# Pacing of the Pool engine's indirect row gathers in the edge walk, with a small SBUF scratch row for it

A Trainium2 kernel in raw Bass, reviewed for correctness before it was run.

## The reference

~~~python
import numpy as np
import jax
import jax.numpy as jnp
def _softmax(x, axis=-1):
    return jax.nn.softmax(x, axis=axis)
def _gelu(x):
    return jax.nn.gelu(x, approximate=True)
def _silu(x):
    return jax.nn.silu(x)
def _sigmoid(x):
    return jax.nn.sigmoid(x)
def _layernorm(x, axis=-1, eps=1e-05):
    m = jnp.mean(x, axis=axis, keepdims=True)
    v = jnp.var(x, axis=axis, keepdims=True)
    return (x - m) / jnp.sqrt(v + eps)
def _scatter_add(tgt, idx, src, axis=0):
    return tgt.at[idx].add(src)
def _segment_sum(src, seg, n):
    return jax.ops.segment_sum(src, seg, n)
kernel_name = 'mk_gnn_ffn_d1_gnn_r8_ab3d14'
def setup_inputs(seed: int=0):
    np.random.seed(seed)
    _w = jnp.asarray
    def _rec_inputs():
        import jax
        import jax.numpy as jnp
        _gk = jax.random.key(seed)
        x = -0.0003713 + 1 * jax.random.normal(jax.random.fold_in(_gk, 1), (12500, 256), jnp.float32)
        _s = jax.random.randint(jax.random.fold_in(_gk, 2), (100000,), 0, 12500, jnp.int32)
        _d = jax.random.randint(jax.random.fold_in(_gk, 3), (100000,), 0, 12500, jnp.int32)
        _loop = jnp.arange(12500, dtype=jnp.int32)
        src = jnp.concatenate([_s, _d, _loop])
        dst = jnp.concatenate([_d, _s, _loop])
        _o = jnp.argsort(dst, stable=True)
        src = src[_o]
        dst = dst[_o]
        return (x, src, dst)
    x, src, dst = _rec_inputs()
    def _L0_gnn_setup():
        import jax, jax.numpy as jnp
        import numpy as np
        N, F_IN, H, C = (6250, 256, 4, 64)
        E = 100000
        NEG_SLOPE = 0.2
        LN_EPS = 1e-05
        key = jax.random.key(seed)
        ks = jax.random.split(key, 8)
        x = jax.random.normal(ks[0], (N, F_IN), dtype=jnp.float32)
        edge_index = jax.random.randint(ks[1], (2, E), 0, N, dtype=jnp.int32)
        W = jax.random.normal(ks[2], (F_IN, H * C), dtype=jnp.float32) * (1.0 / np.sqrt(F_IN))
        att_src = jax.random.normal(ks[3], (H, C), dtype=jnp.float32) * (1.0 / np.sqrt(C))
        att_dst = jax.random.normal(ks[4], (H, C), dtype=jnp.float32) * (1.0 / np.sqrt(C))
        bias = jnp.zeros((H * C,), dtype=jnp.float32)
        ln_gamma = jnp.ones((H * C,), dtype=jnp.float32)
        ln_beta = jnp.zeros((H * C,), dtype=jnp.float32)
        return {'x': x, 'edge_index': edge_index, 'W': W, 'att_src': att_src, 'att_dst': att_dst, 'bias': bias, 'ln_gamma': ln_gamma, 'ln_beta': ln_beta}
    _L0_gnn_all = _L0_gnn_setup()
    _L0_gnn_in = {k: v for k, v in _L0_gnn_all.items() if k in ('W', 'att_src', 'att_dst', 'bias', 'ln_gamma', 'ln_beta')}
    del _L0_gnn_all
    def _L0_ffn_setup():
        import math
        import jax, jax.numpy as jnp
        import numpy as np
        CAPACITY_FACTOR = 1.25
        TOP_K = 2
        LN_EPS = 1e-05
        def _layer_norm(x, gamma, beta):
            mu = jnp.mean(x, axis=-1, keepdims=True)
            var = jnp.var(x, axis=-1, keepdims=True)
            return (x - mu) * jax.lax.rsqrt(var + LN_EPS) * gamma + beta
        key = jax.random.key(seed)
        ks = jax.random.split(key, 4)
        B, S, D, F, E = (8, 512, 256, 512, 8)
        x = jax.random.normal(ks[0], (B, S, D), dtype=jnp.float32)
        Wr = jax.random.normal(ks[1], (D, E), dtype=jnp.float32) / np.sqrt(D)
        br = jnp.zeros((E,), jnp.float32)
        W1 = jax.random.normal(ks[2], (E, D, F), dtype=jnp.float32) / np.sqrt(D)
        b1 = jnp.zeros((E, F), jnp.float32)
        W2 = jax.random.normal(ks[3], (E, F, D), dtype=jnp.float32) / np.sqrt(F)
        b2 = jnp.zeros((E, D), jnp.float32)
        gamma = jnp.ones((D,), jnp.float32)
        beta = jnp.zeros((D,), jnp.float32)
        return {'x': x, 'Wr': Wr, 'br': br, 'W1': W1, 'b1': b1, 'W2': W2, 'b2': b2, 'gamma': gamma, 'beta': beta}
    _L0_ffn_all = _L0_ffn_setup()
    _L0_ffn_in = {k: v for k, v in _L0_ffn_all.items() if k in ('Wr', 'br', 'W1', 'b1', 'W2', 'b2', 'gamma', 'beta')}
    del _L0_ffn_all
    return {'x': x, 'src': src, 'dst': dst, 'L0_gnn_W': _L0_gnn_in['W'], 'L0_gnn_att_src': _L0_gnn_in['att_src'], 'L0_gnn_att_dst': _L0_gnn_in['att_dst'], 'L0_gnn_bias': _L0_gnn_in['bias'], 'L0_gnn_ln_gamma': _L0_gnn_in['ln_gamma'], 'L0_gnn_ln_beta': _L0_gnn_in['ln_beta'], 'L0_ffn_Wr': _L0_ffn_in['Wr'], 'L0_ffn_br': _L0_ffn_in['br'], 'L0_ffn_W1': _L0_ffn_in['W1'], 'L0_ffn_b1': _L0_ffn_in['b1'], 'L0_ffn_W2': _L0_ffn_in['W2'], 'L0_ffn_b2': _L0_ffn_in['b2'], 'L0_ffn_gamma': _L0_ffn_in['gamma'], 'L0_ffn_beta': _L0_ffn_in['beta']}
def reference(x, src, dst, L0_gnn_W, L0_gnn_att_src, L0_gnn_att_dst, L0_gnn_bias, L0_gnn_ln_gamma, L0_gnn_ln_beta, L0_ffn_Wr, L0_ffn_br, L0_ffn_W1, L0_ffn_b1, L0_ffn_W2, L0_ffn_b2, L0_ffn_gamma, L0_ffn_beta):
    import jax
    import jax.numpy as jnp
    def _L0_gnn_ref(x, edge_index, W, att_src, att_dst, bias, ln_gamma, ln_beta):
        import jax, jax.numpy as jnp
        import numpy as np
        N, F_IN, H, C = (6250, 256, 4, 64)
        E = 100000
        NEG_SLOPE = 0.2
        LN_EPS = 1e-05
        n = x.shape[0]
        loops = jnp.arange(n, dtype=edge_index.dtype)
        src = jnp.concatenate([edge_index[0], loops])
        dst = jnp.concatenate([edge_index[1], loops])
        h = (x @ W).reshape(n, H, C)
        a_src = jnp.einsum('nhc,hc->nh', h, att_src)
        a_dst = jnp.einsum('nhc,hc->nh', h, att_dst)
        alpha = a_src[src] + a_dst[dst]
        alpha = jax.nn.leaky_relu(alpha, NEG_SLOPE)
        amax = jax.ops.segment_max(alpha, dst, num_segments=n)
        alpha = jnp.exp(alpha - amax[dst])
        asum = jax.ops.segment_sum(alpha, dst, num_segments=n)
        alpha = alpha / (asum[dst] + 1e-16)
        msg = alpha[:, :, None] * h[src]
        out = jax.ops.segment_sum(msg, dst, num_segments=n)
        out = out.reshape(n, H * C) + bias
        mu = out.mean(axis=-1, keepdims=True)
        var = out.var(axis=-1, keepdims=True)
        out = (out - mu) * jax.lax.rsqrt(var + LN_EPS) * ln_gamma + ln_beta
        return jax.nn.relu(out)
    def _L0_ffn_ref(x, Wr, br, W1, b1, W2, b2, gamma, beta):
        import math
        import jax, jax.numpy as jnp
        import numpy as np
        CAPACITY_FACTOR = 1.25
        TOP_K = 2
        LN_EPS = 1e-05
        def _layer_norm(x, gamma, beta):
            mu = jnp.mean(x, axis=-1, keepdims=True)
            var = jnp.var(x, axis=-1, keepdims=True)
            return (x - mu) * jax.lax.rsqrt(var + LN_EPS) * gamma + beta
        B, S, D = x.shape
        E = Wr.shape[1]
        N = B * S
        K = TOP_K
        logits = jnp.mean(x, axis=1) @ Wr + br
        routing_weights = jax.nn.softmax(logits, axis=-1)
        capacity = float(math.ceil(N * CAPACITY_FACTOR / E))
        expected_loads = routing_weights.sum(axis=0) * (N / B)
        scale = jnp.where(expected_loads > capacity, capacity / expected_loads, 1.0)
        routing_weights = jax.nn.softmax(routing_weights * scale, axis=-1)
        rw_tok = jnp.broadcast_to(routing_weights[:, None, :], (B, S, E)).reshape(N, E)
        top_w, top_i = jax.lax.top_k(rw_tok, K)
        top_w = jax.nn.softmax(top_w, axis=-1)
        xf = x.reshape(N, D)
        h = jax.nn.gelu(jnp.einsum('nd,edf->enf', xf, W1) + b1[:, None, :], approximate=False)
        y = jnp.einsum('enf,efd->end', h, W2) + b2[:, None, :]
        w_dense = jnp.zeros((N, E), x.dtype).at[jnp.arange(N)[:, None], top_i].add(top_w)
        out = jnp.einsum('ne,end->nd', w_dense, y).reshape(B, S, D)
        out = _layer_norm(out + x, gamma, beta)
        return out
    edge_index = jnp.stack([src, dst])
    x = x + _L0_gnn_ref(_layernorm(x, axis=-1), edge_index, L0_gnn_W, L0_gnn_att_src, L0_gnn_att_dst, L0_gnn_bias, L0_gnn_ln_gamma, L0_gnn_ln_beta)
    x = x + _L0_ffn_ref(_layernorm(x, axis=-1)[None], L0_ffn_Wr, L0_ffn_br, L0_ffn_W1, L0_ffn_b1, L0_ffn_W2, L0_ffn_b2, L0_ffn_gamma, L0_ffn_beta)[0]
    return x
_drawn_inputs = setup_inputs
def setup_inputs(seed=0):
    import zlib
    import numpy as np
    out = dict(_drawn_inputs(seed))
    spreads = {'L0_gnn_bias': (0.0, 0.1),
     'L0_gnn_ln_gamma': (1.0, 0.2),
     'L0_gnn_ln_beta': (0.0, 0.1),
     'L0_ffn_br': (0.0, 0.8),
     'L0_ffn_b1': (0.0, 0.406),
     'L0_ffn_b2': (0.0, 0.277),
     'L0_ffn_gamma': (1.0, 0.2),
     'L0_ffn_beta': (0.0, 0.1)}
    factors = {}
    for name, (base, spread) in spreads.items():
        noise = np.random.default_rng([zlib.crc32(name.encode()), seed]).standard_normal(out[name].shape)
        drawn = base * np.exp(spread * noise) if base else spread * noise
        out[name] = jnp.asarray(drawn.astype(out[name].dtype))
    for name, factor in factors.items():
        out[name] = (out[name] * factor).astype(out[name].dtype)
    return out
~~~

## The kernel before

This version passed the check below.

Parts that the change does not touch are left out, as marked.

~~~python
from contextlib import ExitStack
import math
import concourse.bass as bass
from concourse import mybir
F32 = mybir.dt.float32
BF16 = mybir.dt.bfloat16
I32 = mybir.dt.int32
U32 = mybir.dt.uint32
ALU = mybir.AluOpType
ACT = mybir.ActivationFunctionType
X = mybir.AxisListType.X
P = 128
TILES = 14
EARLY = 10
ACT_TILES = 4
CHUNK = TILES * P
WALK = 6
RING = 4
ROWS_RING = 4
PAIR_RING = 4
NEG_SLOPE, LN_EPS, DEN_EPS = 0.2, 1e-5, 1e-16
ROOT_SEED = 1597463007.0
BIG = 1e30
CAPACITY_FACTOR = 1.25
GROUP = 512
def sizes(N, E):
    chunks = -(-E // CHUNK)
    steps = chunks + N // P + 1
    steps = -(-(steps - 3) // (RING * WALK)) * RING * WALK + 3
    blocks = -(-(N + P) // (2 * P)) * 2
    groups = -(-N // GROUP)
    return chunks, steps, blocks, groups
class At:
    def __init__(self, k, mul, off):
        self.k, self.mul, self.off = k, mul, off
    def number(self, lead=0):
        return self.k * self.mul + (self.off + lead)
    def slot(self, lead=0, ring=None):
        return (self.off + lead) % (ring or self.mul)
    def landed(self, dmas, lead=0, ring=None):
        ring = ring or self.mul
        return self.k * (16 * dmas * (self.mul // ring)) + 16 * dmas * ((self.off + lead) // ring + 1)
class Ticks:
    def __init__(self, sem, names, back):
        self.sem, self.names, self.back, self.at = sem, names.split(), back, 0
        assert len(set(self.names)) == len(self.names)
    def mark(self, name, ins):
        assert self.names[self.at % len(self.names)] == name, (name, self.names[self.at % len(self.names)])
        self.at += 1
        ins.then_inc(self.sem, 1)
    def value(self, name, at, lead=0):
        n = len(self.names)
        return at.k * (n * at.mul) + ((at.off + lead + self.back) * n + self.names.index(name) + 1)
    def wait(self, eng, name, at, lead=0):
        eng.wait_ge(self.sem, self.value(name, at, lead))
    def skip(self, eng, names, at):
        i = self.names.index(names[0])
        assert self.names[i:i + len(names)] == list(names) and self.at % len(self.names) == i
        eng.wait_ge(self.sem, self.value(names[0], at) - 1)
        eng.sem_inc(self.sem, len(names))
        self.at += len(names)
    def credit(self, eng, ahead=(), rounds=0):
        full = self.back - (rounds or bool(ahead))
        self.at = self.names.index(ahead[0]) if ahead else 0
        eng.sem_inc(self.sem, len(self.names) * full + self.at)
    def rest(self, eng, ahead, then=None):
        n, a = self.names.index(then[0]) if then else len(self.names), self.at
        assert self.names[a - len(ahead):a] == list(ahead)
        if a < n:
            eng.wait_ge(self.sem, len(self.names) * (self.back - 1) + a)
            eng.sem_inc(self.sem, n - a)
        self.at = n if then else 0
def build(nc, x, src_t, dst, W, att_src, att_dst, g_bias, g_gamma, g_beta, Wr, br, W1, b1, W2, b2,
          f_gamma, f_beta, out, N, E):
    D = x.shape[1]
    H, C = att_src.shape
    NE, _, F = W1.shape
    KD, KF = D // P, F // P
    chunks, STEPS, BLOCKS, GROUPS = sizes(N, E)
    HC1 = H * (C + 1)
    ONE, AS, AD = HC1, HC1 + 1, HC1 + 1 + H
    TW = AD + H
    R5 = 1 + H
    SR = R5 * TILES
    SHIFT, HAS = HC1, HC1 + H
    AW = HAS + 1
    SCHED = 256
    assert STEPS + 8 <= SCHED and SR <= P and D == H * C
    QB = GROUP // P
    PAIRS = BLOCKS // 2
    PAIR = 2 * P
    LOADED = PAIRS // PAIR_RING * PAIR_RING + 3
    SCHED_AT = (3 * PAIR_RING, 9 * PAIR_RING, 11 * PAIR_RING)
    assert PAIRS >= 12 * PAIR_RING and LOADED * 2 <= BLOCKS + ROWS_RING - 1
    QL = -(-(N - (GROUPS - 1) * GROUP) // P)
    XO_ROWS = (GROUPS + 1) * GROUP
    with ExitStack() as ctx:
        def sb(name, shape, dt=F32):
            return ctx.enter_context(nc.sbuf_tensor(name, shape, dt))
        def sem(name):
            return ctx.enter_context(nc.semaphore(name))
        bank = [ctx.enter_context(nc.psum_tensor(f"bank{i}", [P, 512], F32)) for i in range(8)]
        table = nc.dram_tensor("table", [BLOCKS * P, TW], F32, kind="Internal").ap()
        x_mid = nc.dram_tensor("x_mid", [XO_ROWS, D], F32, kind="Internal").ap()
        ident = sb("ident", [P, P])
        ident_b = sb("ident_b", [P, P], BF16)
        iota_col = sb("iota_col", [P, 1])
        ones = sb("ones", [P, P])
        eps = sb("eps", [P, 1])
        zeros = sb("zeros", [P, D])
        g_aff = sb("g_aff", [P, 3, D])
        f_aff = sb("f_aff", [P, 2, D])
        wx = sb("wx", [P, KD, D + 2 * H])
        att = sb("att", [P, 2, D])
        st1 = sb("st1", [P, PAIR_RING, 2, 6])
        mv1 = sb("mv1", [P, PAIR_RING, 2, 2])
        y1 = sb("y1", [P, PAIR_RING, 2, 2])
        first = sb("first", [1, 257], I32)
        gap = sb("gap", [1, 256], I32)
        lows = sb("lows", [1, 3, 256])
        s_both = sb("s_both", [P, 2, 256])
        s_cmp = sb("s_cmp", [P, 256])
        s_col = sb("s_col", [P, 2, 4])
        s_out = sb("s_out", [P, 2, 2])
        s_diag = sb("s_diag", [P, 2, 2, P])
        step_tab = sb("step_tab", [1, 2, SCHED], I32)
        w_tab = sb("w_tab", [P, SCHED])
        tot_i = sb("tot_i", [1, 2], I32)
        spare = sb("spare", [1, TILES], I32)
        idx = [sb(f"idx{i}", [P, TILES], I32) for i in range(RING)]
        dst_s = sb("dst_s", [SR, 2, P], I32)
        dst_b = sb("dst_b", [P, 2, CHUNK], I32)
        tab_w = sb("tab_w", [P, RING, TW])
        x_w = sb("x_w", [P, RING, D])
        rows = sb("rows", [P, RING, TILES, TW])
        msg = sb("msg", [P, 2, TILES, HC1])
        oh = sb("oh", [P, 2, TILES, P])
        oh_b = sb("oh_b", [P, TILES, P], BF16)
        ohT = sb("ohT", [P, 2, TILES, P], BF16)
        wcur = sb("wcur", [P, 2, 2])
        node = sb("node", [P, 2])
        sel = sb("sel", [P, RING])
        mask = sb("mask", [P, RING])
        newseg = sb("newseg", [SR, 2, P + 1])
        pen = sb("pen", [SR, 2, P])
        asrc = sb("asrc", [P, SR])
        runmax = sb("runmax", [SR, P])
        lastmax = sb("lastmax", [SR, P])
        last_p = sb("last_p", [P, TILES, 3, R5], BF16)
        last_r = sb("last_r", [P, TILES, R5])
        node_v = sb("node_v", [P, TILES, R5])
        nohas = sb("nohas", [P, TILES])
        mtile = sb("mtile", [P, TILES, H])
        mnode = sb("mnode", [P, H])
        zn = sb("zn", [P, H])
        adsh = sb("adsh", [P, RING, 2 * H])
        adsh_p = sb("adsh_p", [P, 3, 2 * H], BF16)
        adsh_r = sb("adsh_r", [P, 2 * H])
        edge_v = sb("edge_v", [P, TILES, 2 * H])
        ze = sb("ze", [P, TILES, H])
        le = sb("le", [P, TILES, H])
        we = sb("we", [P, TILES, H])
        acc = sb("acc", [P, AW])
        carry = sb("carry", [1, AW])
        r_t = sb("r_t", [1, 1])
        r_m = sb("r_m", [1, 2, H])
        r_d = sb("r_d", [1, 2 * H])
        r_f = sb("r_f", [1, 2 * H])
        r_c = sb("r_c", [1, HC1])
        zs = sb("zs", [P, H])
        ws = sb("ws", [P, H])
        num = sb("num", [P, HC1])
        rden = sb("rden", [P, H])
        o = sb("o", [P, D])
        st2 = sb("st2", [P, 6])
        mv2 = sb("mv2", [P, 2])
        ln2 = sb("ln2", [P, 4])
        m_lhs = sb("m_lhs", [P, 2])
        x_o = sb("x_o", [P, 2, D + 2])
        zrow = sb("zrow", [1, D + 1])
        zcol = sb("zcol", [P, KD])
        wr_sb = sb("wr_sb", [P, KD, NE])
        rt = sb("rt", [1, 16, NE])
        top_i = sb("top_i", [1, NE], U32)
        top_ii = sb("top_ii", [1, NE], I32)
        wtop = sb("wtop", [P, 2])
        b1_sb = sb("b1_sb", [P, 2, KF])
        b2_sb = sb("b2_sb", [P, 2, D])
        b2_w = sb("b2_w", [P, D])
        fst = sb("fst", [P, QB, 6])
        fmv = sb("fmv", [P, QB, 2])
        ft = sb("ft", [P, QB])
        fv = sb("fv", [P, QB])
        fh = sb("fh", [P, QB])
        fq = sb("fq", [P, QB])
        flat_msg = msg[:, :, :, :].rearrange("p a t c -> p (a t c)")
        flat_rows = rows[:, :, :, :].rearrange("p a t c -> p (a t c)")
        def part(flat, at, *shape):
            names = "abcd"[:len(shape)]
            assert at + math.prod(shape) <= flat.shape[1]
            return flat[:, at:at + math.prod(shape)].rearrange(
                f"p ({' '.join(names)}) -> p {' '.join(names)}", **dict(zip(names, shape)))
        n_in, n_row, n_xT = PAIR_RING * 2 * D, PAIR_RING * 2 * TW, 4 * KD * P
        x_in = part(flat_msg, 0, PAIR_RING, 2, D)
        row_out = part(flat_msg, n_in, PAIR_RING, 2, TW)
        xT = part(flat_msg, n_in + n_row, 2, 2, KD, P)
        w_att = part(flat_msg, n_in + n_row + n_xT, KD, 2, D)
        hT = part(flat_msg, 0, 2 * KF, GROUP)
        fxn = part(flat_msg, 2 * TILES * HC1 - 2 * QB * D, 2, QB, D)
        assert 2 * TILES * HC1 - 2 * QB * D >= max(TILES * HC1, 2 * KF * GROUP)
        slot_size, n_w = TILES * TW, 2 * KD * F
        fx = part(flat_rows, 0, 3, QB, D)
        w1_sb = part(flat_rows, slot_size, 2, KD, F)
        w2_sb = part(flat_rows, slot_size + n_w, 2, KF, D)
        fo = part(flat_rows, slot_size + 2 * n_w, 2, QB, D)
        fxT = part(flat_rows, 3 * slot_size, 2, KD, GROUP)
        assert 3 * QB * D <= slot_size and slot_size + 2 * n_w + 2 * QB * D <= 3 * slot_size
        s_w = sem("s_w")
        s_att = sem("s_att")
        s_aff = sem("s_aff")
        s_x = [sem(f"s_x{i}") for i in range(PAIR_RING)]
        s_tab = [sem(f"s_tab{i}") for i in range(PAIR_RING)]
        s_pad = sem("s_pad")
        s_sched = sem("s_sched")
        s_first_idx = sem("s_first_idx")
        s_idx = [sem(f"s_idx{i}") for i in range(RING)]
        s_dst = [sem(f"s_dst{i}") for i in range(2)]
        s_rows = [sem(f"s_rows{i}") for i in range(RING)]
        s_win = [sem(f"s_win{i}") for i in range(RING)]
        s_mid = sem("s_mid")
        s_fwr = sem("s_fwr")
        s_fw1 = [sem(f"s_fw1_{i}") for i in range(2)]
        s_fb1 = sem("s_fb1")
        s_fw2 = sem("s_fw2")
        s_fx = [sem(f"s_fx{i}") for i in range(3)]
        s_stored = sem("s_stored")
        s_const = sem("s_const")
        s_pool = sem("s_pool")
        s_setup = sem("s_setup")
        s_once = sem("s_once")
        s_exp = sem("s_exp")
        s_nested = sem("s_nested")
        s_granted = sem("s_granted")
        s_dve_held = sem("s_dve_held")
        s_sp_held = sem("s_sp_held")
        p1_pe = Ticks(sem("p1_pe"), "T* R0 R1", 4)
        p1_dve = Ticks(sem("p1_dve"), "xT* stats* mv*", 4)
        p1_act = Ticks(sem("p1_act"), "row0 lg0 row1 lg1 ln* rstd*", 4)
        MSGS = [f"msg{i}" for i in range((TILES - ACT_TILES) // 2)]
        dve2 = Ticks(sem("dve2"), """
            EDGE_V self_z ZE self_l LE SEL* D MASK* DMIN LAST_HI* LAST_R* LAST_MID* LAST_LO* msg0 msg1 msg2 msg3 r_t msg4
            wcur^ r_sc newseg^ r_mn node^ r_d1 r_d pen^ NODE_V* RUNMAX^ NOHAS* LASTMAX^ MTILE* ohT0^ MNODE* AD* MAXSELF* ohT^ ZN*
            accshift SHIFT* mergedshift HI* self_d REST* MID* merged0 merged1 LO* merged2 merged3 num0 num1 num2 num3 den rden
            biased0 biased1 biased2 biased3 st mv gam normed xmid st_m mv_m""", 6)
        FIRST_ROW = 6
        act2 = Ticks(sem("act2"), """oh_b* we we_act carry msgs0 asrc^ msgs rexp acc carried oh* wself ln2 y2 lhs ln1 y1""", 6)
        pe2 = Ticks(sem("pe2"), "nodemax* agg lT^ lastT^ turned^ expand* half router carry", 6)
        sp2 = Ticks(sem("sp2"), "stored", 6)
        fin = At(0, 1, 0)
        fin_act = Ticks(sem("fin_act"), "ln2 y2 lhs", 0)
        ROOT = "v vh seed sq0 t0 r0 sq1 t1 r1 sq2 t2 rstd".split()
        DVE3_A = ["st", "mv"] + ROOT + ["xn", "xT"]
        ROOT2 = [n + "'" for n in ROOT]
        HID = [f"h{i}" for i in range(2 * KF)]
        dve3 = Ticks(sem("dve3"), " ".join(DVE3_A) + " res b2 st2 mv2 " + " ".join(ROOT2) + " gam normed out", 2)
        act3 = Ticks(sem("act3"), " ".join(HID), 2)
        pe3 = Ticks(sem("pe3"), " ".join(HID) + " half xT out", 2)
        sp3 = Ticks(sem("sp3"), "stored", 3)
        psX = [bank[i][:, :].rearrange("p (b k n) -> p b k n", b=2, k=KD) for i in (0, 1)]
        psH = [bank[i][:, 0:D + 2 * H] for i in (2, 3, 6, 7)]
        psW = bank[4][:, 0:D + 2 * H]
        psS = bank[5]
        psT, psR, psM = bank[0][0:SR, 0:P], bank[0][:, P:P + SR], bank[0][:, P + SR:P + 4 * SR]
        psO = [bank[i][:, :].bitcast(BF16)[:, 0:TILES // 2 * P] for i in (1, 2)]
        psE = bank[3][:, 0:3 * 2 * H * TILES]
        psA = bank[4][:, 0:HC1]
        psC, psZ = bank[5][0:1, 0:AW], bank[7][0:1, 0:D + 1]
        psV = bank[6][:, 0:TILES * H].rearrange("p (t h) -> p t h", h=H)
        psF = [bank[i][:, :] for i in (0, 1)]
        psU = [bank[i][:, :] for i in (2, 3, 4, 5)]
        psY = [bank[i][:, :].rearrange("p (q d) -> p q d", d=D) for i in (6, 7)]
        N_ATT = 3
        N_WX = N_ATT + 1
        N_LOWS = N_WX + 9
        N_DIAG = N_LOWS + 1 + 2 * 9 + 4
        N_SETUP = N_DIAG + 2
        N_MEAN = N_SETUP + 1 + 2
        N_EXP = [N_MEAN + 4, N_MEAN + 13, N_MEAN + 20]
        N_TOP = N_EXP[2] + 3
        N_EXPERT = N_TOP + 5
        WTOP = 9
# ... lines 292 to 356 left out
                c = sp.value_load(step_tab[0:1, 1, bass.ds(at.number(5), 1)], min_val=0, max_val=chunks - 1)
                sp.dma_start(idx[slot][:, :], src_t[bass.ds(c * P, P), :]).then_inc(s_idx[slot], 16)
            def load_dst(slot, c):
                sp.dma_start(dst_s[:, slot, :], dst.rearrange("(t o e) -> t o e", o=1, e=P)
                             [bass.ds(c * TILES, TILES), :, :].to_broadcast([TILES, R5, P])).then_inc(s_dst[slot], 16)
                sp.dma_start(dst_b[:, slot, :], dst.rearrange("(a e) -> a e", e=CHUNK)
                             [bass.ds(c, 1), :].to_broadcast([P, CHUNK])).then_inc(s_dst[slot], 16)
            def load_window(at, lead):
                slot = at.slot(lead)
                w = sp.value_load(step_tab[0:1, 0, bass.ds(at.number(lead), 1)], min_val=0, max_val=N)
                sp.dma_start(tab_w[:, slot, :], table[bass.ds(w, P), :]).then_inc(s_win[slot], 16)
                sp.dma_start(x_w[:, slot, :], x[bass.ds(w, P), :]).then_inc(s_win[slot], 16)
            def step(at, lo, hi):
                before, prev, own, ahead, far = among(lo, hi)
                if ahead:
                    sp.wait_ge(s_rows[at.slot(1)], at.landed(TILES, 1))
                    hold(sp, s_sp_held)
                    load_edges(at)
                if far:
                    dve2.wait(sp, "ohT^", at)
                    hold(sp, s_sp_held)
                    load_dst(at.slot(0, 2), sp.value_load(step_tab[0:1, 1, bass.ds(at.number(4), 1)],
                                                          min_val=0, max_val=chunks - 1))
                if prev and at.off > 1:
                    sp.wait_ge(s_mid, at.k * (16 * RING) + 16 * (at.off - 1))
                    hold(sp, s_sp_held)
                sp2.skip(sp, ["stored"], at)
                if prev:
                    dve2.wait(sp, "xmid", at)
                    hold(sp, s_sp_held)
                    w = sp.value_load(step_tab[0:1, 0, bass.ds(at.number(-1), 1)], min_val=0, max_val=N)
                    sp.dma_start(x_mid[bass.ds(w, P), :], x_o[:, at.slot(-1, 2), 0:D]).then_inc(s_mid, 16)
                    if ahead:
                        load_window(at, 3)
            sp2.credit(sp, rounds=2)
            pairs(0, PAIRS // PAIR_RING * PAIR_RING)
            for at in each_pair(PAIRS // PAIR_RING * PAIR_RING, PAIRS):
                pair(at, False)
            total = steps_to_run(sp)
            for j in range(2):
                load_dst(j, sp.value_load(step_tab[0:1, 1, j:j + 1], min_val=0, max_val=chunks - 1))
            for j in range(PAIR_RING):
                sp.wait_ge(s_tab[j], 16 * (len(range(j, PAIRS, PAIR_RING)) + 1))
                sp.wait_ge(s_x[j], 16 * len(range(j, LOADED, PAIR_RING)))
            sp.wait_ge(s_pad, 16 * (len(pads) - PAIR_RING))
            for j in range(RING):
                load_window(At(0, RING, 0), j)
            walk(sp, total, step)
            last, over_last = behind(total)
            def load_group(at, lead):
                sp.dma_start(fx[:, at.slot(lead), :, :],
                             x_mid[bass.ds(at.number(lead) * GROUP, GROUP), :].rearrange("(q p) d -> p q d", p=P))\
                  .then_inc(s_fx[at.slot(lead)], 16)
            dve2.wait(sp, MSGS[-1], last, -2)
            hold(sp, s_sp_held)
            act2.wait(sp, "msgs", last, -2)
            hold(sp, s_sp_held)
            load_group(At(0, 3, 0), 0)
            load_group(At(0, 3, 0), 1)
            step(last, -2, 0)
            step(over_last, -2, -1)
            for slot in range(RING):
                for sem_, n in ((s_idx, (total + (RING + RING - 1 - slot)) // RING * 16),
                                (s_win, (total + (2 + RING - 1 - slot)) // RING * 32)):
                    sp.wait_ge(sem_[slot], n)
                    hold(sp, s_sp_held)
            for slot in range(2):
                sp.wait_ge(s_dst[slot], (total + (2 + 2 - slot)) // 2 * 32)
                hold(sp, s_sp_held)
            sp.wait_ge(s_setup, N_TOP)
            picked = [sp.value_load(top_ii[0:1, i:i + 1], min_val=0, max_val=NE - 1) for i in range(2)]
            for i, e in enumerate(picked):
                sp.dma_start(w1_sb[:, i, :, :],
                             W1[bass.ds(e, 1), :, :].rearrange("o (k p) f -> p (o k) f", p=P)).then_inc(s_fw1[i], 16)
                sp.dma_start(b1_sb[:, i, :], b1[bass.ds(e, 1), :].rearrange("o (k p) -> p (o k)", p=P),
                             allow_slow_non_contiguous=True).then_inc(s_fb1, 16)
            for i, e in enumerate(picked):
                sp.dma_start(w2_sb[:, i, :, :],
                             W2[bass.ds(e, 1), :, :].rearrange("o (k p) f -> p (o k) f", p=P)).then_inc(s_fw2, 16)
                sp.dma_start(b2_sb[:, i, :], b2[bass.ds(e, 1), :].to_broadcast([P, D])).then_inc(s_fw2, 16)
            sp.wait_ge(s_mid, total * 16)
            hold(sp, s_sp_held)
            sp3.credit(sp)
            with sp.Fori(0, (GROUPS - 1) // 6) as k:
                for j in range(6):
                    at3, at2 = At(k * 2, 3, j), At(k * 3, 2, j)
                    dve3.wait(sp, "out", at2, -1)
                    hold(sp, s_sp_held)
                    load_group(at3, 2)
                    dve3.wait(sp, "out", at2)
                    hold(sp, s_sp_held)
                    sp.dma_start(out[bass.ds(at2.number() * GROUP, GROUP), :].rearrange("(q p) d -> p q d", p=P),
                                 fo[:, at2.slot(), :, :]).then_inc(s_stored, 16)
                    sp.wait_ge(s_stored, at2.k * 32 + 16 * (j + 1))
                    hold(sp, s_sp_held)
                    sp3.skip(sp, ["stored"], at2)
            last = At(0, 2, GROUPS - 1)
            dve3.wait(sp, "out", last)
            hold(sp, s_sp_held)
            tail = [(r, min(P, N - r)) for r in range((GROUPS - 1) * GROUP, N, P)]
            for q, (r, n) in enumerate(tail):
                sp.dma_start(out[r:r + n, :], fo[0:n, last.slot(), q, :]).then_inc(s_stored, 16)
            sp.wait_ge(s_stored, 16 * (GROUPS - 1 + len(tail)))
            for j in range(3):
                sp.wait_ge(s_fx[j], 16 * len([g for g in range(GROUPS + 1) if g % 3 == j]))
        @block.gpsimd
        def _(pool):
            pool.iota(iota_col[:, :], [[0, 1]], base=0, channel_multiplier=1,
                      allow_small_or_imprecise_dtypes=True).then_inc(s_const, 1)
            pool.memset(ones[:, :], 1.0).then_inc(s_const, 1)
            pool.memset(eps[:, :], LN_EPS).then_inc(s_const, 1)
            pool.memset(zeros[:, :], 0.0).then_inc(s_const, 1)
            pool.memset(ident[:, :], 0.0).then_inc(s_const, 1)
            pool.wait_ge(s_const, 5)
            pool.affine_select(out=ident[:, :], in_=ident[:, :], compare_op=ALU.not_equal, fill=1.0, base=0,
                               pattern=[[-1, P]], channel_multiplier=1).then_inc(s_const, 1)
            pool.memset(row_out[:, :, :, :], 1.0).then_inc(s_pool, 1)
            pool.memset(newseg[:, :, :], 1.0).then_inc(s_pool, 1)
            pool.memset(acc[:, :], 1.0).then_inc(s_pool, 1)
            pool.memset(carry[:, :], 0.0).then_inc(s_pool, 1)
            pool.memset(mask[:, :], 0.0).then_inc(s_pool, 1)
            pool.memset(x_o[:, :, :], 0.0).then_inc(s_pool, 1)
            total = steps_to_run(pool)
            for j in range(RING):
                c = pool.value_load(step_tab[0:1, 1, j:j + 1], min_val=0, max_val=chunks - 1)
                pool.dma_start(idx[j][:, :], src_t[bass.ds(c * P, P), :]).then_inc(s_first_idx, 16)
            pool.wait_ge(s_first_idx, 16 * RING)
            for j in range(RING):
                pool.sem_inc(s_idx[j], 16)
            for j in range(PAIR_RING):
                pool.wait_ge(s_tab[j], 16 * (len(range(j, PAIRS, PAIR_RING)) + 1))
            def gather(at, lo, hi):
                slot = at.slot(1)
                if not among(lo, hi)[3]:
                    return
                pool.wait_ge(s_idx[slot], at.landed(1, 1))
                hold(pool, s_granted)
                act2.wait(pool, "msgs", at, -3)
                hold(pool, s_granted)
                dve2.wait(pool, MSGS[-1], at, -3)
                hold(pool, s_granted)
                pe2.wait(pool, "expand*", at, -3)
                hold(pool, s_granted)
                for t in range(TILES):
                    if t == FIRST_ROW:
                        pe2.wait(pool, "lT^", at, -2)
                        hold(pool, s_granted)
                    pool.indirect_dma_start(rows[:, slot, t, :], None, table,
                                            bass.IndirectOffsetOnAxis(ap=idx[slot][:, t:t + 1], axis=0),
                                            bounds_check=None, oob_is_err=False).then_inc(s_rows[slot], 16)
            walk(pool, total, gather)
            last = behind(total)[0]
            act2.wait(pool, "msgs", last, -3)
            hold(pool, s_granted)
            dve2.wait(pool, MSGS[-1], last, -3)
            hold(pool, s_granted)
            for t in range(TILES):
                pool.dma_start(spare[0:1, t:t + 1], src_t[0:1, t:t + 1]).then_inc(s_rows[RING - 1], 16)
        @block.tensor
        def _(pe):
            pe.wait_ge(s_const, 6)
            pe.wait_ge(s_w, 16)
            for k in range(KD):
                pe.matmul(psW[:, 0:D], ones[:, :], wx[:, k, 0:D], start=(k == 0), stop=(k == KD - 1))
            p1_pe.credit(pe, ahead=["T*"])
            def transpose_pair(at, lead):
                pe.wait_ge(s_x[at.slot(lead)], at.landed(1, lead))
                p1_dve.wait(pe, "xT*", at, lead - 3)
                for b in range(2):
                    for k in range(KD):
                        mm = pe.transpose(psX[(at.off + lead) % 2][:, b, k, :],
                                          x_in[:, at.slot(lead), b, k * P:(k + 1) * P], ident[:, :])
                p1_pe.mark("T*", mm)
            transpose_pair(At(0, PAIR_RING, 0), 0)
            p1_pe.rest(pe, ["T*"])
            pe.wait_ge(s_setup, N_ATT)
            for k in range(KD):
                mm = pe.matmul(psW[:, D:], ones[:, :], wx[:, k, D:], start=(k == 0), stop=(k == KD - 1))
            mm.then_inc(s_once, 1)
            pe.wait_ge(s_setup, N_WX)
            def pair(at, more):
                if more:
                    transpose_pair(at, 1)
                else:
                    p1_pe.skip(pe, ["T*"], at)
                p1_dve.wait(pe, "xT*", at, -1)
                for b in range(2):
                    p1_act.wait(pe, ("lg0", "lg1")[b], at, -2)
                    for k in range(KD):
                        mm = pe.matmul(psH[at.off % 2 * 2 + b], xT[:, at.off % 2, b, k, :], wx[:, k, :],
                                       start=(k == 0), stop=(k == KD - 1))
                    p1_pe.mark(("R0", "R1")[b], mm)
            def pairs(begin, end):
                with pe.Fori(begin // PAIR_RING, end // PAIR_RING) as k:
                    for j in range(PAIR_RING):
                        pair(At(k, PAIR_RING, j), True)
            pairs(0, SCHED_AT[0])
            pe.wait_ge(s_setup, N_LOWS)
            pe.matmul(psS[:, 0:256], ones[0:1, :], lows[0:1, 1, :], start=True, stop=True)
            pe.matmul(psS[:, 256:512], ones[0:1, :], lows[0:1, 2, :], start=True, stop=True).then_inc(s_once, 1)
            pairs(SCHED_AT[0], SCHED_AT[1])
            pe.wait_ge(s_setup, N_DIAG)
            for i in range(2):
                for half in range(2):
                    mm = pe.matmul(psS[:, i * SCHED + half * P:i * SCHED + (half + 1) * P], ones[:, :], s_diag[:, i, half, :],
                                   start=True, stop=True)
            mm.then_inc(s_once, 1)
            pairs(SCHED_AT[1], PAIRS // PAIR_RING * PAIR_RING)
            for at in each_pair(PAIRS // PAIR_RING * PAIR_RING, PAIRS):
                pair(at, at.number() < PAIRS - 1)
            p1_act.wait(pe, "lg1", each_pair(PAIRS - 1, PAIRS)[0])
            pe.matmul(bank[7][0:1, 0:D], zeros[:, 0:1], zeros[:, :], start=True, stop=False, skip_group_check=True)
            pe.matmul(bank[7][0:1, D:D + 1], zeros[:, 0:1], zeros[:, 0:1], start=False, stop=False,
                      skip_group_check=True)
            pe2.credit(pe, rounds=2)
            total = steps_to_run(pe)
            def step(at, lo, hi):
                s, q = at.slot(0, 2), at.slot(-1, 2)
                before, prev, own, ahead, far = among(lo, hi)
                def sums(tiles, of, lead, name):
                    for t in tiles:
                        if t == TILES - ACT_TILES:
                            act2.wait(pe, "msgs0", at, lead)
                        elif t == TILES - ACT_TILES // 2:
                            act2.wait(pe, "msgs", at, lead)
                        elif t % 2 == 0 and t // 2 < len(MSGS):
                            dve2.wait(pe, MSGS[t // 2], at, lead)
                        mm = pe.matmul(psA, oh[:, of, t, :], msg[:, of, t, :], start=(t == 0), stop=(t == TILES - 1))
                    pe2.mark(name, mm)
                if ahead:
                    dve2.wait(pe, "LAST_LO*", at)
                    act2.wait(pe, "oh_b*", at)
                    for t in range(TILES):
                        mm = pe.matmul(psM[:, t * 3 * R5:(t + 1) * 3 * R5], oh_b[:, t, :],
                                       last_p[:, t, :, :].rearrange("p a r -> p (a r)"), start=True, stop=True)
                    pe2.mark("nodemax*", mm)
                else:
                    pe2.skip(pe, ["nodemax*"], at)
                if prev:
                    sums(range(EARLY, TILES), q, -1, "agg")
                else:
                    pe2.skip(pe, ["agg"], at)
                if far:
                    act2.wait(pe, "asrc^", at)
                    pe2.mark("lT^", pe.matmul(psT, asrc[:, :], ident[:, :], start=True, stop=True))
                    dve2.wait(pe, "LASTMAX^", at)
                    pe2.mark("lastT^", pe.matmul(psR, lastmax[:, :], ident[0:SR, 0:SR], start=True, stop=True))
                    dve2.wait(pe, "ohT^", at)
                    act2.wait(pe, "oh*", at)
                    for t in range(TILES):
                        ps, c = psO[2 * t // TILES], t % (TILES // 2) * P
                        mm = pe.transpose(ps[:, c:c + P], ohT[:, s, t, :], ident_b[:, :])
                    pe2.mark("turned^", mm)
                else:
                    pe2.skip(pe, ["lT^", "lastT^", "turned^"], at)
                if ahead:
                    dve2.wait(pe, "LO*", at)
                    for t in range(TILES):
                        mm = pe.matmul(psE[:, t * 6 * H:(t + 1) * 6 * H], ohT[:, q, t, :],
                                       adsh_p[:, :, :].rearrange("p a r -> p (a r)"), start=True, stop=True)
                    pe2.mark("expand*", mm)
                else:
                    pe2.skip(pe, ["expand*"], at)
                if own:
                    act2.wait(pe, "acc", at)
                    sums(range(0, EARLY), s, 0, "half")
                else:
                    pe2.skip(pe, ["half"], at)
                if prev:
                    act2.wait(pe, "lhs", at)
                    dve2.wait(pe, "mv_m", at, -1)
                    pe2.mark("router", pe.matmul(psZ, m_lhs[:, s:s + 1], x_o[:, s, 0:D + 1], start=False, stop=False,
                                                 skip_group_check=True))
                    dve2.wait(pe, "merged3", at)
                    act2.wait(pe, "carry", at)
                    pe2.mark("carry", pe.matmul(psC, sel[:, at.slot(-1):at.slot(-1) + 1], acc[:, :], start=True, stop=True))
                else:
                    pe2.skip(pe, ["router", "carry"], at)
            walk(pe, total, step)
            last, over_last = behind(total)
            step(last, -2, 0)
            step(over_last, -2, -1)
            pe3.credit(pe, ahead=["xT"])
            def transpose_rows(at, lead):
                dve3.wait(pe, "xn", at, lead - 1)
                dve3.wait(pe, "xT", at, lead - 2)
                for k in range(KD):
                    for q in range(QB):
                        mm = pe.transpose(psF[k][:, q * P:(q + 1) * P],
                                          fxn[:, at.slot(lead), q, k * P:(k + 1) * P], ident[:, :])
                pe3.mark("xT", mm)
            def group(at):
                dve3.wait(pe, "xT", at, -1)
                for f in range(2 * KF):
                    e, fk = divmod(f, KF)
                    u = psU[f % len(psU)]
                    g = f - len(psU)
                    act3.wait(pe, HID[g], at, 0 if g >= 0 else -1)
                    if fk == 0:
                        pe.wait_ge(s_fw1[e], 16)
                    for k in range(KD):
# ... lines 658 to 1290 left out
def kernel(**inputs):
# ... lines 1292 to 1294 left out
    N, E = inputs["x"].shape[0], inputs["src"].shape[0]
# ... lines 1296 to 1309 left out
    args = [nc.dram_tensor(f"in_{k}", a.shape, mybir.dt.from_np(a.dtype), kind="ExternalInput").ap()
            for k, a in arrays.items()]
    args.append(nc.dram_tensor("out_0", (N, rows.shape[1]), F32, kind="ExternalOutput").ap())
# ... lines 1313 to 1315 left out
PAD_NODE = 1 << 20
_WEIGHTS = ["L0_gnn_W", "L0_gnn_att_src", "L0_gnn_att_dst", "L0_gnn_bias", "L0_gnn_ln_gamma", "L0_gnn_ln_beta",
# ... lines 1318 to 1320 left out
~~~

## The change

Each step of the edge walk has the Pool engine issue fourteen indirect DMAs that fetch table rows for the next chunk. The change puts a short Pool `memset` on a private one-partition scratch row between neighbouring gathers, so that they do not leave back to back and other work can come between them. The two places where a wait or the end of the step already follows the gather get no spacer. Gathered data, semaphores and waits stay as they were.

~~~diff
--- before.py
+++ after.py
@@ -126,8 +126,9 @@
         step_tab = sb("step_tab", [1, 2, SCHED], I32)
         w_tab = sb("w_tab", [P, SCHED])
         tot_i = sb("tot_i", [1, 2], I32)
         spare = sb("spare", [1, TILES], I32)
+        space = sb("space", [1, 128])
         idx = [sb(f"idx{i}", [P, TILES], I32) for i in range(RING)]
         dst_s = sb("dst_s", [SR, 2, P], I32)
         dst_b = sb("dst_b", [P, 2, CHUNK], I32)
         tab_w = sb("tab_w", [P, RING, TW])
@@ -503,8 +504,10 @@
                         hold(pool, s_granted)
                     pool.indirect_dma_start(rows[:, slot, t, :], None, table,
                                             bass.IndirectOffsetOnAxis(ap=idx[slot][:, t:t + 1], axis=0),
                                             bounds_check=None, oob_is_err=False).then_inc(s_rows[slot], 16)
+                    if t not in (FIRST_ROW - 1, TILES - 1):
+                        pool.memset(space[:, :], 0.0)
             walk(pool, total, gather)
             last = behind(total)[0]
             act2.wait(pool, "msgs", last, -3)
             hold(pool, s_granted)
~~~

## The check

The check is the build for the chip, then a run in the instruction-level simulator with its race detector on. The run must end, and the outputs must be finite and agree with the reference within bounds. The ways it can end:

A. it passes
B. a data race: two accesses to the same memory (SBUF, PSUM or DRAM) that nothing orders, a PSUM bank conflict among them
C. a semaphore race: a wait that different increments can meet, or an increment or clear that is not ordered with a wait and can change what the wait sees
D. deadlock or hang: instructions wait on each other for ever, whether the build finds the cycle, the simulator stops, or the run times out
E. NaN or inf turns up in an output or on the way
F. wrong values: finite, but they differ from the reference by more than the check allows
G. a read of memory that was never written or still holds another tile's data, or an access out of bounds
H. the build refuses the kernel: no space, an operand or instruction that the hardware rules do not allow, or a check of the builder such as low-precision accumulation
I. the chip stops the program with an error

## The review, before the run

The diff adds one SBUF tensor, `space` of [1, 128] fp32, and one instruction inside `gather`: `pool.memset(space[:, :], 0.0)`. Nothing else moves, so the risks are the new buffer, the Pool queue's order and the semaphore counts.

**Who touches `space`.** In the code shown, only this memset names it. No engine reads it and no DMA names it, so there is no read of unwritten bytes, no read-after-write and no write-after-read. The only pairing is one memset against the next, both on Pool and both covering the same 512 bytes of partition 0.

**The write-after-write.** This place deserves the least trust. The memset carries no `then_inc`, and no Pool wait tests its completion, so only program order separates two trips.
- The Trainium skill's GPSIMD page warns that consecutive Pool instructions are no barrier between Q7 cores. Its hazard is an instruction that reads partitions a different core wrote.
- Here every write is to partition 0, which belongs to core 0, and that core takes the instructions in queue order. All writes store the same zeros.
- The setup code does wait before a dependent Pool instruction: `pool.wait_ge(s_const, 5)` stands before `affine_select`. That pair is a read-after-write on `ident`, a stronger hazard.
- `spare[0:1, t:t + 1]` gives each tail DMA its own column, which suits DMAs because they can finish in any order. Engine writes from one queue do not have that problem.
- What remains is a detector that demands a semaphore even for same-engine writes to the same bytes. It would fire at the second memset of the first step.

**Counts.** With `TILES = 14` and `FIRST_ROW = 6`, spacers follow t = 0..4 and 6..12, which is 12 per gathering step. They increment nothing. `s_rows[slot]` still gets 14 × 16 = 224 per gather, and `at.landed(TILES, 1)` still expects 16 × 14 per ring turn. The tail DMAs on `s_rows[RING - 1]` are unchanged. Safe.

**Waits and slot reuse.** The waits on `msgs`, `MSGS[-1]` and `expand*` still precede the first gather. `pe2.wait(pool, "lT^", at, -2)` still precedes row 6. A spacer never comes between a wait and its `hold`: after t = 5 the next thing is the wait, and after t = 13 the step ends. The early return on `among(lo, hi)[3]` skips gathers and spacers alike. Safe.

**Deadlock.** A memset waits on no semaphore, so it adds no edge to the wait graph. It only delays later gathers. Consumers wait on completion counts, as SP does with `sp.wait_ge(s_rows[at.slot(1)], at.landed(TILES, 1))`, so later arrival is tolerated. An outer trip of the loop runs up to RING × WALK = 24 steps, so at most about 288 small instructions join one trip, which is no plausible cause of a timeout.

**Space.** A [1, 128] tensor costs 512 bytes on all partitions.
- The large tensors are `rows` 4·14·269·4 = 60,256 bytes, `msg` 29,120, `oh` 14,336, `dst_b` 14,336 and `ohT` 7,168.
- All `sb` tensors sum to about 182,400 bytes before padding, and about 182,900 with `space`.
- The Trainium skill's SBUF page leaves about 208 KiB, or 212,992 bytes, on trn2. There are roughly 30,000 bytes to spare.
- Later tensors shift by 512 bytes, which keeps element alignment. Overlays such as `part(flat_rows, ...)` are relative to their own tensor. Safe.

**Operand legality.** The memset is fp32 in SBUF on one partition. Pool already runs memsets of this kind on `carry[:, :]`, also a one-partition tensor. No PSUM is involved.

**Numerics.** No value that reaches an output changes. Every output operand comes from the same instructions in the same per-engine order.

**Shared port.** Pool and Vector can block each other on the shared SBUF pair, but that changes timing only. Ordering still comes from semaphores.

Chances: A 72%, B 20%, C 1%, D 3%, E 0.5%, F 1%, G 1%, H 1%, I 0.5%.

Forecast: A.

## The result

The version failed with a data race.

~~~text
RaceCondition: Single-core race (core 0)
WRITE(space) without proper synchronization with prior op WRITE(space) which is Pool instruction #23, but this WRITE is only synchronized with Pool instructions through #17.
Prior Instruction I-1526 :  PL Memset out=[dt.float32@space_set:[[128, 1], [1, 128]]] mode=Const constant=0 
Current Instruction I-1530 :  PL Memset out=[dt.float32@space_set:[[128, 1], [1, 128]]] mode=Const constant=0 
~~~

## The repair

A later version passed the same check. Against the failing version:

~~~diff
--- before.py
+++ after.py
@@ -121,19 +121,19 @@
         s_both = sb("s_both", [P, 2, 256])
         s_cmp = sb("s_cmp", [P, 256])
         s_col = sb("s_col", [P, 2, 4])
         s_out = sb("s_out", [P, 2, 2])
         s_diag = sb("s_diag", [P, 2, 2, P])
         step_tab = sb("step_tab", [1, 2, SCHED], I32)
         w_tab = sb("w_tab", [P, SCHED])
         tot_i = sb("tot_i", [1, 2], I32)
         spare = sb("spare", [1, TILES], I32)
-        space = sb("space", [1, 128])
+        space = sb("space", [1, TILES, 128])
         idx = [sb(f"idx{i}", [P, TILES], I32) for i in range(RING)]
         dst_s = sb("dst_s", [SR, 2, P], I32)
         dst_b = sb("dst_b", [P, 2, CHUNK], I32)
         tab_w = sb("tab_w", [P, RING, TW])
         x_w = sb("x_w", [P, RING, D])
         rows = sb("rows", [P, RING, TILES, TW])
         msg = sb("msg", [P, 2, TILES, HC1])
         oh = sb("oh", [P, 2, TILES, P])
         oh_b = sb("oh_b", [P, TILES, P], BF16)
@@ -238,18 +238,19 @@
         s_const = sem("s_const")
         s_pool = sem("s_pool")
         s_setup = sem("s_setup")
         s_once = sem("s_once")
         s_exp = sem("s_exp")
         s_nested = sem("s_nested")
         s_granted = sem("s_granted")
         s_dve_held = sem("s_dve_held")
         s_sp_held = sem("s_sp_held")
+        s_spaced = sem("s_spaced")
         p1_pe = Ticks(sem("p1_pe"), "T* R0 R1", 4)
         p1_dve = Ticks(sem("p1_dve"), "xT* stats* mv*", 4)
         p1_act = Ticks(sem("p1_act"), "row0 lg0 row1 lg1 ln* rstd*", 4)
         MSGS = [f"msg{i}" for i in range((TILES - ACT_TILES) // 2)]
         dve2 = Ticks(sem("dve2"), """
             EDGE_V self_z ZE self_l LE SEL* D MASK* DMIN LAST_HI* LAST_R* LAST_MID* LAST_LO* msg0 msg1 msg2 msg3 r_t msg4
             wcur^ r_sc newseg^ r_mn node^ r_d1 r_d pen^ NODE_V* RUNMAX^ NOHAS* LASTMAX^ MTILE* ohT0^ MNODE* AD* MAXSELF* ohT^ ZN*
             accshift SHIFT* mergedshift HI* self_d REST* MID* merged0 merged1 LO* merged2 merged3 num0 num1 num2 num3 den rden
             biased0 biased1 biased2 biased3 st mv gam normed xmid st_m mv_m""", 6)
@@ -492,27 +493,31 @@
                     return
                 pool.wait_ge(s_idx[slot], at.landed(1, 1))
                 hold(pool, s_granted)
                 act2.wait(pool, "msgs", at, -3)
                 hold(pool, s_granted)
                 dve2.wait(pool, MSGS[-1], at, -3)
                 hold(pool, s_granted)
                 pe2.wait(pool, "expand*", at, -3)
                 hold(pool, s_granted)
+                spaces = [t for t in range(TILES) if t not in (FIRST_ROW - 1, TILES - 1)]
+                if at.off > -1:
+                    pool.wait_ge(s_spaced, at.k * (RING * len(spaces)) + (at.off + 1) * len(spaces))
+                    hold(pool, s_granted)
                 for t in range(TILES):
                     if t == FIRST_ROW:
                         pe2.wait(pool, "lT^", at, -2)
                         hold(pool, s_granted)
                     pool.indirect_dma_start(rows[:, slot, t, :], None, table,
                                             bass.IndirectOffsetOnAxis(ap=idx[slot][:, t:t + 1], axis=0),
                                             bounds_check=None, oob_is_err=False).then_inc(s_rows[slot], 16)
-                    if t not in (FIRST_ROW - 1, TILES - 1):
-                        pool.memset(space[:, :], 0.0)
+                    if t in spaces:
+                        pool.memset(space[:, t, :], 0.0).then_inc(s_spaced, 1)
             walk(pool, total, gather)
             last = behind(total)[0]
             act2.wait(pool, "msgs", last, -3)
             hold(pool, s_granted)
             dve2.wait(pool, MSGS[-1], last, -3)
             hold(pool, s_granted)
             for t in range(TILES):
                 pool.dma_start(spare[0:1, t:t + 1], src_t[0:1, t:t + 1]).then_inc(s_rows[RING - 1], 16)
         @block.tensor
~~~

## Which parts matter

Each of these was run through the same check:

- only the part of the repair at lines 130 to 130 (from `space = sb("space", [1, 128])`) of the failing version: failed with a data race, as before
- only the part of the repair at lines 247 to 247 (from `p1_pe = Ticks(sem("p1_pe"), "T* R0 R1", 4)`) of the failing version: failed with a data race, as before
- the repair without its part at lines 130 to 130 (from `space = sb("space", [1, 128])`) of the failing version: was refused by the build ("IndexError: too many indices for AP: access pattern is 2-dimensional, but 3 were indexed /   line 464, in build: @block.gpsimd /   line 515, in _: walk(pool, total, gather)")
- the repair without its part at lines 508 to 509 (from `if t not in (FIRST_ROW - 1, TILES - 1):`) of the failing version: failed with a data race, as before

## Why

The fault is the line `pool.memset(space[:, :], 0.0)` inside `for t in range(TILES):`. With `TILES = 14` and `FIRST_ROW = 6` it runs for t = 0..4 and 6..12, which is 12 times per gather. Every run writes the same 128 elements of partition 0. The line has no `then_inc`, so no semaphore records that a spacer has finished, and no wait in the code shown tests it.

The waits that Pool does make say nothing about earlier spacers. `pool.wait_ge(s_idx[slot], ...)`, the `msgs`, `MSGS[-1]` and `expand*` waits, and the `lT^` wait before row 6 all watch DMAs, other engines or, for the first turn of `s_idx`, Pool's own `sem_inc` from before the walk. No increment shown is attached to a spacer, and these waits carry no word of its completion.

The message follows from this. It names two `Memset` instructions writing all 128 elements of `space`. The earlier one is Pool instruction #23, while the later one is known to come after Pool instructions only through #17. The checker does not count Pool's program order as ordering between two writes of the same bytes. Which t the two instructions belong to is not counted out here.

The repair has four pieces:
- `space = sb("space", [1, TILES, 128])` together with `space[:, t, :]` gives each spacer of one gather its own bytes. The 12 writes of one gather no longer overlap.
- `.then_inc(s_spaced, 1)` on the memset makes completion countable.
- `pool.wait_ge(s_spaced, at.k * (RING * len(spaces)) + (at.off + 1) * len(spaces))` stands before the first row of each gather with `off > -1`. With 12 spacers per gather this is 48·k + 12·(off + 1), which is the increments of all earlier gathers if the first one has k = 0 and off = -1. Row t of one gather is then ordered after row t of the one before.
- `s_spaced = sem("s_spaced")` only declares the semaphore.

The runs of parts bear this out. The new shape alone still races, because `space[:, :]` still covers every row on every memset. The semaphore declaration alone still races. The repair without the memset lines also races.

That last variant says more. Nothing in it increments `s_spaced`, and any gather with `off > -1` would wait for at least 12. If the detector judges instructions as they run, its racing memsets can come only from gathers with `off` at or below -1, where the wait is skipped. If there is just one such gather, this points to two spacers inside one gather. The repair without the new shape is refused with the `IndexError`, since a two-dimensional tensor cannot take three indices.

The repair is a real ordering, not a silenced check: the writes become disjoint within a gather and waited for between gathers. The rewritten condition `if t in spaces:` selects the same t as before and cures nothing by itself.

Three things are not settled. The repair without its wait was not run, though by the code the same row would then be written by successive gathers with no wait on the earlier spacer between them. What the added `hold(pool, s_granted)` contributes cannot be told, as `hold` is among the lines left out. Putting the increment on the old single row with a wait before every memset should also order the writes (not run).

## On a chip

Harm on a chip is unlikely: every spacer writes the same zeros and no code shown reads `space`. The Trainium skill's GPSIMD page gives partition 0 to one Q7 core and describes its stale-data hazard as a read of partitions that a different core wrote. This is reasoning from that page and the code; no run on a chip is shown.

## The review in hindsight

The review found the exact place, called it the one deserving least trust, and even wrote that a strict detector "would fire at the second memset of the first step". It still gave B 20% and chose A.

The step that went wrong is "Engine writes from one queue do not have that problem." It assumed that Pool's program order counts as ordering in the race detector. The support offered was about silicon: one core taking instructions in queue order, equal zeros, no reader. That argues that the bytes come out right on a chip. It does not show that the check counts the two writes as ordered.

The code argued against the assumption. `pool.wait_ge(s_const, 5)` stands before an in-place `affine_select` on `ident`, where input and output share partitions, so the same argument from one core owning the partition would have made that wait needless. The review set it aside as a stronger hazard. The other Pool memsets shown each write a different tensor, so none was a precedent for two unordered writes of the same bytes by one engine. With no `then_inc` on the new line, no semaphore in the code shown signalled its completion.

## What to carry to other kernels

When an instruction with an on-chip output is added inside a loop, ask what orders its second run after its first, even if both run on the same engine and nobody reads the result. Here the race detector did not accept Pool program order, and it did not matter that both writes stored the same constant. Check which runs write disjoint bytes; where bytes are written again (two matmuls on TensorE aside), check that a wait that covers the earlier write, or an explicit drain, comes first. This repair used both, since its rows are reused from gather to gather. A larger tensor alone does not help while each write still covers all of it.
